# A change to a kernel

A Trainium2 kernel in Tile. Each change is traced through the code before it is run; then its result is given, and at the end why.

## The inputs

The reference program's inputs, by name, type and shape:

~~~text
L0_attn_x: float32 [4, 2048, 512]
L0_attn_mu_r: float32 [512]
L0_attn_mu_k: float32 [512]
L0_attn_mu_v: float32 [512]
L0_attn_wkv_w: float32 [512]
L0_attn_wkv_u: float32 [512]
L0_attn_Wr: float32 [512, 512]
L0_attn_Wk: float32 [512, 512]
L0_attn_Wv: float32 [512, 512]
L0_attn_Wo: float32 [512, 512]
L0_ffn_W1: float32 [2048, 512]
L0_ffn_W2: float32 [512, 2048]
L0_ffn_W3: float32 [2048, 512]
~~~

## The kernel

This version passes the check below. Parts that the changes do not touch are left out, as marked.

~~~python
from contextlib import ExitStack
import concourse.bass as bass
import concourse.tile as tile
from concourse import mybir
from concourse.bass import ds, ts
from concourse._compat import with_exitstack
F32 = mybir.dt.float32
AF = mybir.ActivationFunctionType
ALU = mybir.AluOpType
PSUM = bass.MemoryType.PSUM
DRAM = bass.MemoryType.DRAM
P = 128
H = 512
TB = 2 * H
TP = TB // P
OFF = 4
EPS = 1e-5
PP0 = -1e38
class InOrder:
    def __init__(self, tc, engine):
        self.tc, self.engine = tc, engine
    def __getattr__(self, op):
# ... lines 23 to 41 left out
):
    nc = tc.nc
    NT, C = x.shape
    F = 2 * w2.shape[1] * P
    NB = C // P
    KH = NB // 2
    NF = F // P
    NR = (NF + NB) // 2
    QR = NR // 2
    n_blocks = NT // TB
    per_batch = n_blocks // n_batch
    pe, dve, act, pool, sp = (InOrder(tc, e) for e in (nc.tensor, nc.vector, nc.scalar, nc.gpsimd, nc.sync))
    const = ctx.enter_context(tc.tile_pool(name="const", bufs=1))
    ring_a = ctx.enter_context(tc.tile_pool(name="ring_a", bufs=3))
    small = ctx.enter_context(tc.tile_pool(name="small", bufs=2))
    ps = ctx.enter_context(tc.tile_pool(name="ps", bufs=1, space=PSUM))
    dram = ctx.enter_context(tc.tile_pool(name="dram", bufs=1, space=DRAM))
    part_w = dram.tile([3 * KH + NF, P, 7, KH, P], F32, name="part_w")
    down_w = dram.tile([2, 7, KH, P, QR, P], F32, name="down_w")
    deep_w = dram.tile([5, 7, P, QR, P], F32, name="deep_w")
    stat_d = dram.tile([n_blocks, 2, TB], F32, name="stat_d")
    right = const.tile([P, 2, NR, TB], F32, name="right")
    xnT = const.tile([P, NB, OFF + TB], F32, name="xnT")
    tf = const.tile([P, 4, KH, H], F32, name="tf")
    k_sb, v_sb = (const.tile([P, NB, TB], F32, name=n) for n in ("k_sb", "v_sb"))
    pieces_w = const.tile([P, 8, QR, P], F32, name="pieces_w")
    sa, sb = (const.tile([P, OFF + TB], F32, name=n) for n in ("sa", "sb"))
    e1b, e1 = (const.tile([P, TB], F32, name=n) for n in ("e1b", "e1"))
    banks = [ps.tile([P, H], F32, name=f"bank{b}") for b in range(8)]
    turn = [0]
    NP = NF // 2
    def unit(j):
        return right[:, j // NP, j % NP, :]
    def r_of(h):
# ... lines 76 to 79 left out
        flat = pieces_w[:, 4 * (n % 2) : 4 * (n % 2) + 4].rearrange("p u q c -> p (u q c)")
# ... lines 81 to 85 left out
    def bank():
        turn[0] += 1
        return banks[(turn[0] - 1) % 8]
    x_tok = k_sb.rearrange("p b t -> p (b t)").rearrange("p (t c) -> p t c", c=C)
    spread = v_sb[:, 0:2, :]
    stage = [v_sb[:, 2 + s // 2, ts(s % 2, H)] for s in range(4)]
    u2_of = [e1b[:, ts(g, H)] for g in range(KH)]
    x22_of = [e1[:, ts(g, H)] for g in range(KH)]
    mix_of = {1: tf.rearrange("p f k t -> p (f k t)").rearrange("p (b t) -> p b t", t=TB)}
    mix_of[2], mix_of[0] = right[:, 0, 0:NB, :], right[:, 0, NB : 2 * NB, :]
    t4_of = {kind: unit(NP + n) for n, kind in enumerate((1, 2, 0))}
    vec = const.tile([P, 5, NB], F32, name="vec")
    omm = const.tile([P, 3, NB], F32, name="omm")
    weff = const.tile([P, NB], F32, name="weff")
    had_sb, eye_sb, ones = (const.tile([P, P], F32, name=n) for n in ("had_sb", "eye_sb", "ones"))
    neg_half = const.tile([P, TP], F32, name="neg_half")
    carry = const.tile([P, NB, 3], F32, name="carry")
    def load_tokens(i):
        sp.dma_start(out=x_tok, in_=x[ds(i * TB, TB), :].rearrange("(p t) c -> p t c", p=P))
    def load_channels(i, t0=0, n=TB):
        dst = xnT[:, :, OFF + t0 : OFF + t0 + n]
        sp.dma_start(out=dst, in_=xT[:, ds(i * TB + t0, n)].rearrange("(b p) t -> p b t", p=P))
    def token_statistics(key, tok):
        m = tok.shape[1]
        st = small.tile([P, TP, nc.vector.BN_STATS_DIM], F32, tag="st", name=f"st_{key}")
        mv = small.tile([P, TP, nc.vector.BN_AGGR_DIM], F32, tag="mv", name=f"mv_{key}")
        rs = small.tile([P, 2, TP], F32, tag="rs", name=f"rs_{key}")
        for t in range(m):
            dve.bn_stats(out=st[:, t, :], in_=tok[:, t, :])
        for t in range(m):
            dve.bn_aggr(out=mv[:, t, :], in_=st[:, t, :])
        dve.tensor_scalar(rs[:, 0, 0:m], mv[:, 0:m, 1], EPS, None, ALU.add)
        pool.tensor_tensor(rs[:, 0, 0:m], rs[:, 0, 0:m], neg_half[:, 0:m], ALU.pow)
        dve.scalar_tensor_tensor(rs[:, 1, 0:m], mv[:, 0:m, 0], -1.0, rs[:, 0, 0:m], ALU.mult, ALU.mult)
        return rs
    def statistics(i):
        rs = token_statistics(i, x_tok)
        sp.dma_start(out=stat_d[i].rearrange("s (p t) -> p s t", p=P), in_=rs)
        sp.dma_start(out=spread, in_=stat_d[i].unsqueeze(0).to_broadcast([P, 2, TB]))
    def token_before(i):
        if i % per_batch == 0:
            dve.memset(xnT[:, :, OFF - 1 : OFF], 0.0)
        else:
            dve.tensor_copy(xnT[:, :, OFF - 1 : OFF], xnT[:, :, OFF + TB - 1 : OFF + TB])
    def normalize():
        for b in range(NB):
            for s, op in ((0, ALU.mult), (1, ALU.add)):
                xb = xnT[:, b, OFF : OFF + TB]
                dve.tensor_tensor(xb, xb, spread[:, s, :], op)
                yield
    HT = H // P
    def load_first_tokens(t, m):
        src = x[ds(t * P, m * P), :].rearrange("(t p) c -> p t c", p=P)
        sp.dma_start(out=x_tok[:, t : t + m, :], in_=src)
    def first_statistics(half):
        return token_statistics(f"f{half}", x_tok[:, half * HT : (half + 1) * HT, :])
    def first_diagonals(half, rs):
        diag = v_sb[:, half, :].rearrange("p (s t q) -> p s t q", s=2, q=P)
        for t in range(HT):
            dve.tensor_scalar(diag[:, 0, t], eye_sb, rs[:, 0, t : t + 1], None, ALU.mult)
            act.activation(diag[:, 1, t], eye_sb, AF.Copy, scale=rs[:, 1, t : t + 1])
        return diag
    def first_spread(diag):
# ... lines 149 to 152 left out
        return pts
    def first_normalized(half, pts):
        for b in range(NB + 1):
            if b < NB:
# ... lines 157 to 160 left out
            if b:
                mix_here(1, b - 1, half * H, H)
    def mix_before(kind, b, t0=0, n=TB):
        m, before = mix_of[kind][:, b, t0 : t0 + n], xnT[:, b, OFF - 1 + t0 : OFF - 1 + t0 + n]
        act.activation(m, before, AF.Copy, scale=omm[:, kind, b : b + 1])
    def mix_here(kind, b, t0=0, n=TB):
        m, here = mix_of[kind][:, b, t0 : t0 + n], xnT[:, b, OFF + t0 : OFF + t0 + n]
        dve.scalar_tensor_tensor(m, here, vec[:, kind, b : b + 1], m, ALU.mult, ALU.add)
    def mixed_block(kind, b):
        mix_before(kind, b)
        mix_here(kind, b)
    def mixed(kind):
        for b in range(NB):
            mixed_block(kind, b)
    def load_square(i, kind):
        t = half_ring({1: 0, 2: 1, 0: 0}[kind], NB, C)
        sp.dma_start(out=t, in_=wrkv[kind])
        return t
    def projected(kind, w, h, half):
        pt = bank()
# ... lines 181 to 189 left out
    def wkv(h):
# ... lines 191 to 194 left out
        tt, stt, scan, copy = dve.tensor_tensor, dve.scalar_tensor_tensor, dve.tensor_tensor_scan, dve.tensor_copy
# ... lines 196 to 235 left out
        yield
    def quarters(m, first):
        return [m[:, kh * KH : (kh + 1) * KH, first + t * H : first + (t + 1) * H] for kh in range(2) for t in range(2)]
    def by_tile(t):
        return t.rearrange("p (k t) -> p k t", t=H)
    b11, b12, b21, b22 = quarters(xnT, OFF)
    t1, t2, t3, t4 = (tf[:, n] for n in range(4))
    def token_forms():
        sub = ALU.subtract
        pool.tensor_tensor(t1, b12, b11, sub)
        pool.tensor_tensor(t2, b22, t1, sub)
        pool.tensor_tensor(t3, b22, b12, sub)
        pool.tensor_tensor(t4, b21, t2, sub)
    def mix_forms(kind):
        m11, m12, m21, m22 = quarters(mix_of[kind], 0)
        if kind == 1:
            f1, f2 = (by_tile(s[:, OFF : OFF + TB]) for s in (sa, sb))
        else:
            slot = half_ring({2: 1, 0: 0}[kind], 2, KH, H)
            f1, f2 = slot[:, 0], slot[:, 1]
        f4 = by_tile(t4_of[kind])
        right_of[kind] = (m11, m21, m22, f1, f2, m12, f4)
        for out, x, y in ((f1, m12, m11), (f2, m22, f1), (m12, m22, m12), (f4, m21, f2)):
            dve.tensor_tensor(out, x, y, ALU.subtract)
            yield
    right_of = {"up": (b11, b21, b22, t1, t2, t3, t4)}
    def seven(key, w, right, tail, on11, on22, on12):
        m11, m21, m22, f1, f2, f3, f4 = right
        def product(pt, form, right, start):
            for b in range(KH):
                pe.matmul(
# ... lines 267 to 269 left out
        s5 = small.tile([P, H], F32, tag="s5", name=f"s5_{key}")
        pa, pf, pb, pc, pd = (bank() for _ in range(5))
# ... lines 272 to 289 left out
        sub = ALU.subtract
# ... lines 291 to 294 left out
    def forms_in(t):
        seven_forms([t[:, n] for n in range(3, 7)], *(t[:, n] for n in range(4)))
    def load_parts(i, n):
        t = ring_a.tile([P, 7, KH, P], F32, tag="a", name=f"part_{i}_{n}")
        if is_first(i, n):
            sp.dma_start(out=t[:, 0:4], in_=wpart[n])
            forms_in(t)
        else:
            sp.dma_start(out=t, in_=part_w[n])
        return t
# ... lines 305 to 309 left out
    def projected_pair(i, n, w, tail, hook):
        keep_parts(i, n, w)
        kind, g = (1, 2, 0)[n // KH], n % KH
        d11, d12, d21, d22 = (row_of(kind, mh * KH + g)[:, ts(t, H)] for mh in range(2) for t in range(2))
        def out(d, p):
            if kind == 0:
                act.activation(d, p, AF.Tanh, scale=0.5)
            else:
                act.copy(d, p)
        def on11(pa):
            out(d11, pa)
            hook()
        def on22(pa, pb, s5):
            dve.tensor_tensor(d22, pb, s5, ALU.add)
            hook()
        def on12(pc, s5):
            dve.tensor_tensor(d12, pc, s5, ALU.add)
            hook()
        pb, pc, pd = seven(f"{i}_r{n}", w, right_of[kind], tail, on11, on22, on12)
        left = [lambda: out(d21, pd)]
        if kind == 0:
            left += [lambda: out(d22, d22), lambda: out(d12, d12)]
        return left
    def up(i, j, w, tail, step):
        keep_parts(i, 3 * KH + j, w)
        h0, h1 = unit(j)[:, 0:H], unit(j)[:, H:TB]
        def on11(pa):
            act.activation(h0, pa, AF.Tanh, scale=0.5)
        def on22(pa, pb, s5):
            dve.scalar_tensor_tensor(h0, h0, 1.0, pa, ALU.add, ALU.mult)
            step()
            dve.tensor_tensor(pb, pb, s5, ALU.add)
        def on12(pc, s5):
            dve.tensor_tensor(pc, pc, s5, ALU.add)
            step()
        pb, pc, pd = seven(f"{i}_{j}", w, right_of["up"], tail, on11, on22, on12)
        return (
            lambda: act.activation(h1, pc, AF.Tanh, scale=0.5),
            lambda: dve.tensor_tensor(h0, h0, pd, ALU.mult),
            lambda: dve.scalar_tensor_tensor(h1, h1, 1.0, pc, ALU.add, ALU.mult),
            lambda: dve.tensor_tensor(h1, h1, pb, ALU.mult),
        )
# ... lines 352 to 355 left out
    def fold_products(n, m):
        left = []
        for part in (fold[a][:, ts(k, C)] for a in range(n, m) for k in range(2)):
            pt = bank()
            pe.matmul(pt, lhsT=had_sb, rhs=part, start=True, stop=True)
            left.append((part, pt))
        return left
    def fold_evict(left):
        for part, pt in left:
            act.mul(part, pt, 0.5 / float(F) ** 0.5)
    def fold_butterflies():
        at, spare = list(fold), e1
# ... lines 368 to 382 left out
        return sorted(enumerate(at), key=lambda p: p[1] is not e1)
    def down_parts(n):
        t = half_ring(n, 7, KH, P)
        if n >= NP:
            sp.dma_start(out=t[:, 0:4], in_=wo[n - NP])
        return t
    def down_forms(j, at, t):
        n, a = at[j] if j < NP else (j, None)
        def keep(form, src):
            far = down_w[n // QR, form : form + src.shape[1], :, :, n % QR, :]
            sp.dma_start(out=far.rearrange("f g p c -> p (f g) c"), in_=src.rearrange("p f g c -> p (f g) c"))
# ... lines 394 to 397 left out
        forms_in(t)
        return lambda: keep(0, t)
    PARTS = ((0, 0), (1, 0), (1, 1), (0, 1))
    DEEP = (1, 4, 6, 5, 2)
    def deep_forms(m):
        t = pieces_w[:, 0:7]
        for n, (rh, g) in enumerate(PARTS):
            sp.dma_start(out=t[:, n], in_=down_w[rh, DEEP[m], g])
        forms_in(t)
        return t
    def keep_deep(m, t):
        sp.dma_start(out=deep_w[m].rearrange("f p q c -> p f q c"), in_=t)
    def plain(form):
        return [("plain", form, PARTS[n]) for n in (0, 1, 3, 2)]
    def deep(m, *which):
        return [("deep", m, n) for n in which]
    order = (0, 1, 4, 6, 5, 3, 2)
    whole_program = [p for form in order for p in plain(form)]
    p1 = plain(0)
    program = [p1[0], p1[1], *deep(0, 0, 1), p1[2], *deep(0, 2), p1[3], *deep(0, 3, 4, 5), *deep(1, 0), *deep(0, 6)]
    for m, n in ((1, 1), (2, 0), (1, 2), (2, 1), (1, 3), (1, 4), (2, 2), (1, 5), (2, 3), (2, 4), (2, 5), (1, 6), (2, 6)):
        program += deep(m, n)
    for m, n in ((3, 0), (3, 1), (4, 0), (3, 2), (4, 1), (3, 3), (3, 4), (4, 2), (3, 5), (4, 3), (4, 4), (3, 6), (4, 5)):
        program += deep(m, n)
    p7 = plain(3)
    program += [p7[0], *deep(4, 6), *p7[1:]]
    DEEP_AT = (0, 4, 5, 6, 1, 3, 2)
    def piece(i, u):
        return pieces_w[:, (u + 4 - len(program if i else whole_program)) % 8]
    def load_piece(i, u):
        pieces = program if i else whole_program
        if u < len(pieces):
            kind, form, n = pieces[u]
            src = down_w[n[0], form, n[1]] if kind == "plain" else deep_w[form, DEEP_AT[n]]
            sp.dma_start(out=piece(i, u), in_=src)
    whole, lo, hi = slice(0, H), slice(0, H // 2), slice(H // 2, H)
    x11, x12, x22 = stage[0:2], stage[2:4], x22_of
    x21 = x11
    def quarter(kh, half, rh, cols):
        return right[:, kh, rh * QR : (rh + 1) * QR, ds(half * H + cols.start, cols.stop - cols.start)]
    def parts_of(kh, half):
        return [quarter(kh, half, rh, cols) for rh in range(2) for cols in (lo, hi)]
    def difference(out, x0, x1):
        dve.tensor_tensor(out, x0, x1, ALU.subtract)
    def differences(out, x0, x1):
        for o, p0, p1 in zip(out, x0, x1):
            difference(o, p0, p1)
    def add(slot, pt, cols=whole):
        dve.tensor_tensor(slot[:, cols], pt[:, cols], slot[:, cols], ALU.add)
    class Down:
        def __init__(self, i):
            self.i, self.u = i, 0
        def at(self, mh, g, half):
            return ts(mh * KH + g, P), ds(self.i * TB + half * H, H)
        def residual(self, slots, mh, half):
            for g in range(KH):
                c, t = self.at(mh, g, half)
                sp.dma_start(out=slots[g], in_=xT[c, t])
        def store(self, slot, mh, g, half, cols=whole):
            c, t = self.at(mh, g, half)
            sp.dma_start(out=outT[c, t][:, cols], in_=slot[:, cols])
        def product(self, what, pt, rows, cols, start=False):
            assert what == (program if self.i else whole_program)[self.u]
            load_piece(self.i, self.u + 7)
            self.u += 1
            self.matmuls(pt, self.u - 1, rows, cols, start)
        def matmuls(self, pt, u, rows, cols, start=False):
            w = piece(self.i, u)
            for n in range(QR):
# ... lines 467 to 469 left out
                )
        def plain_step(self, form, g, rh, pts, y, start=False):
            self.product(("plain", form, (rh, g)), pts[g], quarter(*y, rh, whole), whole, start and rh == 0)
        def plain_product(self, form, pts, y, then, start=False):
            for g in range(KH):
                for rh in range(2):
                    self.plain_step(form, g, rh, pts, y, start)
                then(g)
    def down_whole(i, advance, next_parts):
        d = Down(i)
        y11, y12, y21, y22 = (parts_of(kh, half) for kh in range(2) for half in range(2))
        pa, pb, pc = ([bank() for _ in range(KH)] for _ in range(3))
        s5 = [small.tile([P, H], F32, tag="s5", name=f"s5_{i}_d{g}") for g in range(KH)]
        d.residual(x11, 0, 0)
        d.plain_product(0, pa, (0, 0), lambda g: act.copy(pb[g], pa[g]), True)
        differences(y11, y12, y11)
        advance(1)
        next_parts()
        def c11(g):
            add(x11[g], pa[g])
            d.store(x11[g], 0, g, 0)
        d.plain_product(1, pa, (1, 0), c11)
        d.residual(x12, 0, 1)
        d.residual(x22, 1, 1)
        advance(8)
        d.plain_product(4, pc, (0, 0), lambda g: act.copy(s5[g], pc[g]), True)
        differences(y12, y22, y12)
        for g in range(KH):
            add(x22[g], s5[g])
        advance(4)
        d.plain_product(6, pc, (1, 1), lambda g: None)
        differences(y22, y22, y11)
        d.plain_product(5, pb, (1, 1), lambda g: act.copy(u2_of[g], pb[g]))
        differences(y21, y21, y22)
        for g in range(KH):
            add(x12[g], pc[g])
            add(x12[g], u2_of[g])
            d.store(x12[g], 0, g, 1)
        d.residual(x21, 1, 0)
        advance(3)
        def c22(g):
            add(x22[g], pb[g])
            d.store(x22[g], 1, g, 1)
        d.plain_product(3, pb, (0, 1), c22)
        advance(7)
        def c21(g):
            add(x21[g], pb[g])
            d.store(x21[g], 1, g, 0)
        d.plain_product(2, pb, (1, 0), c21)
    class Deep:
        def __init__(self, down, m, banks_of, rights, slots):
            self.m = m
            self.down, (self.a, self.b, self.f), self.q, self.t = down, banks_of, rights, slots
            self.s5 = small.tile([P, H // 2], F32, tag="s5", name=f"s5_{down.i}_d{m}")
        def clear(self):
            for pt in (self.a, self.f):
                act.activation(pt[:, lo], had_sb.unsqueeze(1).to_broadcast([P, 2, P]), AF.Copy, scale=0.0)
        def forms(self, *which):
            q11, q12, q21, q22 = self.q
            t1, t2, t3, t4 = self.t
            for n in which:
                difference(*((t1, q12, q11), (t2, q22, t1), (t3, q22, q12), (t4, q21, t2))[n])
        def step(self, *which):
            q11, q12, q21, q22 = self.q
            t1, t2, t3, t4 = self.t
            a, b, f = self.a, self.b, self.f
            for n in which:
                pt, rows, cols = (
                    (a, q11, lo), (f, t1, lo), (b, t2, hi), (a, q22, hi), (a, q21, lo), (b, t3, hi), (b, t4, lo),
                )[n]
                self.down.product(("deep", self.m, n), pt, rows, cols)
                if n == 0:
                    act.copy(b[:, hi], a[:, lo])
                elif n == 1:
                    act.copy(self.s5, f[:, lo])
                elif n == 2:
                    act.copy(a[:, hi], b[:, hi])
                elif n == 5:
                    act.copy(b[:, lo], b[:, hi])
        def onto(self, slots, *which):
            for g in which:
                add(slots[g], (self.a, self.b)[g])
                dve.tensor_tensor(slots[g][:, hi], slots[g][:, hi], self.s5, ALU.add)
    def down(i, advance, next_parts, last):
        d = Down(i)
        y11, y12, y21, y22 = (parts_of(kh, half) for kh in range(2) for half in range(2))
        pa = [bank() for _ in range(KH)]
        sets = [[bank() for _ in range(3)] for _ in range(2)]
        free = [s.rearrange("p f k c -> p (f k c)")[:, 0 : QR * (H // 2)].rearrange("p (q t) -> p q t", q=QR) for s in (
            ring_a.tile([P, 7, KH, P], F32, tag="a", name=f"right_{i}_{n}") for n in range(3))]
        k_flat, tf_flat = k_sb.rearrange("p b t -> p (b t)"), tf.rearrange("p f k t -> p (f k t)")
        in_k, in_tf = (
            [flat[:, ds(n * QR * H // 2, QR * H // 2)].rearrange("p (q t) -> p q t", q=QR) for n in range(3)]
            for flat in (k_flat, tf_flat)
        )
        d0 = Deep(d, 0, sets[0], y21, [*free, in_tf[0]])
        d1 = Deep(d, 1, sets[1], y11, [*in_k, in_tf[1]])
        d2 = Deep(d, 2, sets[0], y22, [*free, in_tf[2]])
        d3 = Deep(d, 3, sets[1], y22, [*in_k, y22[2]])
        d4 = Deep(d, 4, sets[0], y21, [*free, y21[2]])
        def forms(out, x0, x1, n):
            difference(out[n], x0[n], x1[n])
        def first(g, rh):
            d.plain_step(0, g, rh, pa, (0, 0), True)
        d.residual(x11, 0, 0)
        d.residual(x12, 0, 1)
        d.residual(x22, 1, 1)
        d0.clear()
        d0.forms(0, 1, 2, 3)
        first(0, 0)
        first(0, 1)
        d1.clear()
        add(x11[0], pa[0])
        advance(1)
        d0.step(0, 1)
        first(1, 0)
        for n in (0, 1):
            forms(y11, y12, y11, n)
        d1.forms(0)
        d0.step(2)
        for n in (0, 1):
            forms(y12, y22, y12, n)
        first(1, 1)
        add(x11[1], pa[1])
        for g in range(KH):
            act.copy(u2_of[g], pa[g])
        for n in (2, 3):
            forms(y11, y12, y11, n)
        d1.forms(1)
        d0.step(3, 4)
        d0.onto(x11, 0)
        d1.forms(2, 3)
        d0.step(5)
        d1.step(0)
        d0.step(6)
        for n in (2, 3):
            forms(y12, y22, y12, n)
        d2.forms(0)
        d0.onto(x11, 1)
        d2.clear()
        d2.forms(1)
        d1.step(1)
        d2.step(0)
        d2.forms(2, 3)
        d1.step(2)
        d2.step(1)
        d1.step(3, 4)
        for n in (0, 1):
            forms(y22, y22, y11, n)
        for g in range(KH):
            d.store(x11[g], 0, g, 0)
        d1.onto(x12, 0)
        d1.onto(x22, 0)
        d2.step(2)
        d3.forms(0)
        d1.step(5)
        advance(2)
        d2.step(3)
        forms(y22, y22, y11, 3)
        d2.step(4)
        forms(y22, y22, y11, 2)
        d2.onto(x12, 0)
        d.residual(x21, 1, 0)
        d2.step(5)
        d3.clear()
        for n in (0, 1):
            forms(y21, y21, y22, n)
        d1.step(6)
        d1.onto(x12, 1)
        d1.onto(x22, 1)
        d2.step(6)
        d2.onto(x12, 1)
        d3.step(0)
        d4.clear()
        d3.step(1)
        d3.forms(1)
        d4.forms(0)
        d4.step(0)
        for n in (3, 2):
            forms(y21, y21, y22, n)
        d3.step(2)
        d4.forms(1)
        d4.step(1)
        d3.forms(2)
        d3.step(3)
        advance(2)
        d3.step(4)
        d3.forms(3)
        d4.step(2)
        d4.forms(2)
        d3.onto(u2_of, 0)
        act.copy(pa[0], u2_of[0])
        d3.step(5)
        def c12(g):
            add(x12[g], u2_of[g])
            d.store(x12[g], 0, g, 1)
        c12(0)
        d4.step(3)
        advance(2)
        d4.step(4)
        d4.forms(3)
        d3.step(6)
        d3.onto(u2_of, 1)
        act.copy(pa[1], u2_of[1])
        c12(1)
        d4.step(5)
        d4.onto(x21, 0)
        d.plain_step(3, 0, 0, pa, (0, 1))
        advance(2)
        d4.step(6)
        d4.onto(x21, 1)
        next_parts()
        advance(7)
        def ends(pt, g, cols=whole):
            for slots, half in ((x22, 1), (x21, 0)):
                add(slots[g], pt, cols)
                d.store(slots[g], 1, g, half, cols)
        d.plain_step(3, 0, 1, pa, (0, 1))
        ends(pa[0], 0)
        if not last:
            for rh in range(2):
                d.plain_step(3, 1, rh, pa, (0, 1))
            ends(pa[1], 1)
            return
        other = sets[0][2]
        act.copy(other[:, hi], pa[1][:, hi])
        for pt, cols in ((pa[1], lo), (other, hi)):
            for rh in range(2):
                d.matmuls(pt, d.u + rh, quarter(0, 1, rh, cols), cols)
            ends(pt, 1, cols)
    pool.memset(neg_half, -0.5)
    pool.memset(ones, 1.0)
    load_first_tokens(0, 2)
    load_first_tokens(2, 2)
    sp.dma_start(out=had_sb, in_=had)
    sp.dma_start(out=eye_sb, in_=eye)
    sp.dma_start(out=vec, in_=vecs.rearrange("p (v c) -> p v c", v=5))
# ... lines 707 to 721 left out
    first_normalized(0, spread_0)
    fold_evict(left)
    diag_1 = first_diagonals(1, first_statistics(1))
    pending = {}
    for i in range(n_blocks):
        last = i + 1 == n_blocks
        if i % per_batch == 0:
            dve.memset(carry[:, :, 0:1], PP0)
            dve.memset(carry[:, :, 1:3], 0.0)
        pieces = (None for h in range(NB) for _ in wkv(h))
        def step():
            next(pieces, None)
        tail = ()
        if i == 0:
            for kind, after in ((1, 2), (2, 0), (0, None)):
                w = w_next
                if after is not None:
                    w_next = load_square(i, after)
                    if kind != 1:
                        mixed(after)
                if kind == 2:
                    token_forms()
                for n in range(2 * NB):
                    if kind == 1:
                        if n == NB - 1:
# ... lines 747 to 755 left out
                    if kind == 2 and n == 2:
                        fold_evict(fold_products(5, NP))
                        folded = fold_butterflies()
            parts = [load_parts(i, 3 * KH + n) for n in range(2)]
        else:
            def mix_chores(*kinds):
                for kind in kinds:
                    mix_before(kind, 0)
                    for b in range(NB):
                        if b + 1 < NB:
                            mix_before(kind, b + 1)
                        mix_here(kind, b)
                        yield
                    yield from mix_forms(kind)
            for kind in (1, 2) if i == 1 else (1,):
                next(pending[kind])
            chores, hooks = mix_chores(0) if i == 1 else mix_chores(2, 0), [0]
            for n in range(3 * KH):
                parts.append(load_parts(i, n + 2))
                if n == KH:
                    token_forms()
                def hook():
                    hooks[0] += 1
                    for _ in range(1 if i == 1 or hooks[0] % 3 else 2):
                        next(chores, None)
                    if hooks[0] in (9, 11, 12, 14, 15, 17, 18):
                        step()
                tail = projected_pair(i, n, parts.pop(0), tail, hook)
        for j in range(NF):
            if j + 2 < NF:
                parts.append(load_parts(i, 3 * KH + j + 2))
            if i == 0 and j <= NR:
                if j > 1:
                    keep_down()
# ... lines 790 to 792 left out
                    if j == 0:
                        keep_down()
                    t_next = down_parts(j + 1) if j + 1 < NR else None
            if i == 1 and j in (3, 5, 7, 9, 11):
                keep_deep(j // 2 - 1, t)
            if i == 1 and j in (1, 3, 5, 7, 9):
                t = deep_forms(j // 2)
            if j == NF - 1:
                for u in range(7):
                    load_piece(i, u)
            tail = up(i, j, parts.pop(0), tail, step)
        for f in tail:
            f()
        for _ in pieces:
            pass
        def next_tokens():
            token_before(i + 1)
            load_channels(i + 1)
            statistics(i + 1)
            yield
            yield from normalize()
            for kind in (1, 2) if i == 0 else (1,):
                for b in range(NB):
                    mixed_block(kind, b)
                    yield
                pending[kind] = mix_forms(kind)
                for _ in range(3):
                    next(pending[kind])
                    yield
        chores = iter(()) if last else next_tokens()
        def advance(n):
            for _ in range(n):
                next(chores, None)
        def next_parts():
            if not last:
                parts.extend(load_parts(i + 1, n) for n in range(2))
        if not last:
            load_tokens(i + 1)
        if i == 0:
            down_whole(i, advance, next_parts)
        else:
            down(i, advance, next_parts, last)
def kernel(**inputs):
    import numpy as np
    import concourse.bacc as bacc
# ... lines 838 to 840 left out
    B, T, C = x.shape
# ... lines 842 to 846 left out
    F, KH = a["ffn_W1"].shape[0], C // P // 2
    def square(w):
        return w.T.reshape(C // P, P, C).transpose(1, 0, 2)
    def parts(w_t):
        return w_t.reshape(2, KH, P, -1)
    w1, w3 = (parts(a["ffn_" + n].T).reshape(2, KH, P, F // P, P) for n in ("W1", "W3"))
# ... lines 853 to 871 left out
    args = {
        n: nc.dram_tensor(n, v.shape, mybir.dt.from_np(v.dtype), kind="ExternalInput").ap() for n, v in arrays.items()
    }
    out = nc.dram_tensor("out", (C, B * T), F32, kind="ExternalOutput").ap()
# ... lines 876 to 880 left out
~~~

## The check

Each version is built for the chip and then run in the instruction-level simulator with its race detector on. The run must end, and the outputs must be finite and agree with the reference within bounds. A version can fail by a data race, a semaphore race, a deadlock, NaN or inf, wrong values, a read of memory that it has not written, or a refusal by the build. The simulator fills memory that was never written with NaN and refuses most reads of bytes that still belong to an earlier tile. Tile gives a tile its slot at its first write; tiles of one tag take their slots in the order in which the code first writes them, while other ready work may be reordered; a deadlock over slots is found when the kernel is built.

## Change 1, to the kernel above

~~~diff
--- before.py
+++ after.py
@@ -1,4 +1,5 @@
 from contextlib import ExitStack
+from itertools import chain
 import concourse.bass as bass
 import concourse.tile as tile
 from concourse import mybir
@@ -58,7 +59,7 @@
     dram = ctx.enter_context(tc.tile_pool(name="dram", bufs=1, space=DRAM))
     part_w = dram.tile([3 * KH + NF, P, 7, KH, P], F32, name="part_w")
     down_w = dram.tile([2, 7, KH, P, QR, P], F32, name="down_w")
-    deep_w = dram.tile([5, 7, P, QR, P], F32, name="deep_w")
+    deep_w = dram.tile([6, 7, P, QR, P], F32, name="deep_w")
     stat_d = dram.tile([n_blocks, 2, TB], F32, name="stat_d")
     right = const.tile([P, 2, NR, TB], F32, name="right")
     xnT = const.tile([P, NB, OFF + TB], F32, name="xnT")
@@ -86,14 +87,16 @@
     def bank():
         turn[0] += 1
         return banks[(turn[0] - 1) % 8]
-    x_tok = k_sb.rearrange("p b t -> p (b t)").rearrange("p (t c) -> p t c", c=C)
+    k_flat, v_flat = (t.rearrange("p b t -> p (b t)") for t in (k_sb, v_sb))
+    tf_flat = tf.rearrange("p f k t -> p (f k t)")
+    x_first, x_tok = (flat.rearrange("p (t c) -> p t c", c=C) for flat in (k_flat, tf_flat))
     spread = v_sb[:, 0:2, :]
     stage = [v_sb[:, 2 + s // 2, ts(s % 2, H)] for s in range(4)]
     u2_of = [e1b[:, ts(g, H)] for g in range(KH)]
     x22_of = [e1[:, ts(g, H)] for g in range(KH)]
-    mix_of = {1: tf.rearrange("p f k t -> p (f k t)").rearrange("p (b t) -> p b t", t=TB)}
-    mix_of[2], mix_of[0] = right[:, 0, 0:NB, :], right[:, 0, NB : 2 * NB, :]
-    t4_of = {kind: unit(NP + n) for n, kind in enumerate((1, 2, 0))}
+    mix_of = {1: tf_flat.rearrange("p (b t) -> p b t", t=TB), 2: right[:, 0, 0:NB, :], 0: right[:, 0, NB : 2 * NB, :]}
+    mix_later = {1: right[:, 0, NB : 2 * NB, :], 2: right[:, 1, 0:NB, :], 0: right[:, 1, NB : 2 * NB, :]}
+    t4_of = {kind: unit(1 + n) for n, kind in enumerate((1, 2, 0))}
     vec = const.tile([P, 5, NB], F32, name="vec")
     omm = const.tile([P, 3, NB], F32, name="omm")
     weff = const.tile([P, NB], F32, name="weff")
@@ -119,9 +122,25 @@
         dve.scalar_tensor_tensor(rs[:, 1, 0:m], mv[:, 0:m, 0], -1.0, rs[:, 0, 0:m], ALU.mult, ALU.mult)
         return rs
     def statistics(i):
-        rs = token_statistics(i, x_tok)
+        sums = small.tile([P, 2, TP], F32, tag="sums", name=f"sums_{i}")
+        rs = small.tile([P, 2, TP], F32, tag="rs", name=f"rs_{i}")
+        mean = small.tile([P, TP], F32, tag="mean", name=f"mean_{i}")
+        for t in range(TP):
+            tok = x_tok[:, t, :]
+            act.activation(tok, tok, AF.Copy, accum_out=sums[:, 0, t : t + 1])
+            yield
+        pool.tensor_scalar(mean, sums[:, 0, :], -1.0 / C, None, ALU.mult)
+        for t in range(TP):
+            tok = x_tok[:, t, :]
+            act.activation(tok, tok, AF.Square, bias=mean[:, t : t + 1], accum_out=sums[:, 1, t : t + 1])
+            if t + 1 < TP:
+                yield
+        pool.tensor_scalar(rs[:, 0, :], sums[:, 1, :], 1.0 / C, EPS, ALU.mult, ALU.add)
+        pool.tensor_tensor(rs[:, 0, :], rs[:, 0, :], neg_half, ALU.pow)
+        pool.tensor_tensor(rs[:, 1, :], mean, rs[:, 0, :], ALU.mult)
         sp.dma_start(out=stat_d[i].rearrange("s (p t) -> p s t", p=P), in_=rs)
         sp.dma_start(out=spread, in_=stat_d[i].unsqueeze(0).to_broadcast([P, 2, TB]))
+        yield
     def token_before(i):
         if i % per_batch == 0:
             dve.memset(xnT[:, :, OFF - 1 : OFF], 0.0)
@@ -136,9 +155,9 @@
     HT = H // P
     def load_first_tokens(t, m):
         src = x[ds(t * P, m * P), :].rearrange("(t p) c -> p t c", p=P)
-        sp.dma_start(out=x_tok[:, t : t + m, :], in_=src)
+        sp.dma_start(out=x_first[:, t : t + m, :], in_=src)
     def first_statistics(half):
-        return token_statistics(f"f{half}", x_tok[:, half * HT : (half + 1) * HT, :])
+        return token_statistics(f"f{half}", x_first[:, half * HT : (half + 1) * HT, :])
     def first_diagonals(half, rs):
         diag = v_sb[:, half, :].rearrange("p (s t q) -> p s t q", s=2, q=P)
         for t in range(HT):
@@ -240,12 +259,10 @@
         return t.rearrange("p (k t) -> p k t", t=H)
     b11, b12, b21, b22 = quarters(xnT, OFF)
     t1, t2, t3, t4 = (tf[:, n] for n in range(4))
-    def token_forms():
-        sub = ALU.subtract
-        pool.tensor_tensor(t1, b12, b11, sub)
-        pool.tensor_tensor(t2, b22, t1, sub)
-        pool.tensor_tensor(t3, b22, b12, sub)
-        pool.tensor_tensor(t4, b21, t2, sub)
+    def token_forms(eng):
+        for out, x, y in ((t1, b12, b11), (t2, b22, t1), (t3, b22, b12), (t4, b21, t2)):
+            eng.tensor_tensor(out, x, y, ALU.subtract)
+            yield
     def mix_forms(kind):
         m11, m12, m21, m22 = quarters(mix_of[kind], 0)
         if kind == 1:
@@ -398,7 +415,7 @@
         forms_in(t)
         return lambda: keep(0, t)
     PARTS = ((0, 0), (1, 0), (1, 1), (0, 1))
-    DEEP = (1, 4, 6, 5, 2)
+    DEEP = (1, 4, 6, 5, 2, 3)
     def deep_forms(m):
         t = pieces_w[:, 0:7]
         for n, (rh, g) in enumerate(PARTS):
@@ -415,12 +432,12 @@
     whole_program = [p for form in order for p in plain(form)]
     p1 = plain(0)
     program = [p1[0], p1[1], *deep(0, 0, 1), p1[2], *deep(0, 2), p1[3], *deep(0, 3, 4, 5), *deep(1, 0), *deep(0, 6)]
-    for m, n in ((1, 1), (2, 0), (1, 2), (2, 1), (1, 3), (1, 4), (2, 2), (1, 5), (2, 3), (2, 4), (2, 5), (1, 6), (2, 6)):
-        program += deep(m, n)
-    for m, n in ((3, 0), (3, 1), (4, 0), (3, 2), (4, 1), (3, 3), (3, 4), (4, 2), (3, 5), (4, 3), (4, 4), (3, 6), (4, 5)):
-        program += deep(m, n)
-    p7 = plain(3)
-    program += [p7[0], *deep(4, 6), *p7[1:]]
+    for m, *which in (
+        (1, 1), (5, 0), (1, 2), (5, 4), (2, 0), (1, 3, 4), (5, 1), (2, 1), (5, 2), (1, 5), (2, 2), (5, 3), (1, 6),
+        (2, 3, 4), (5, 5), (2, 5), (5, 6), (3, 0), (2, 6), (3, 1), (4, 0), (3, 2), (4, 1), (3, 3, 4), (4, 4, 2), (3, 5),
+        (4, 5), (3, 6), (4, 3, 6),
+    ):
+        program += deep(m, *which)
     DEEP_AT = (0, 4, 5, 6, 1, 3, 2)
     def piece(i, u):
         return pieces_w[:, (u + 4 - len(program if i else whole_program)) % 8]
@@ -475,7 +492,7 @@
                 for rh in range(2):
                     self.plain_step(form, g, rh, pts, y, start)
                 then(g)
-    def down_whole(i, advance, next_parts):
+    def down_whole(i, chores, next_parts):
         d = Down(i)
         y11, y12, y21, y22 = (parts_of(kh, half) for kh in range(2) for half in range(2))
         pa, pb, pc = ([bank() for _ in range(KH)] for _ in range(3))
@@ -483,20 +500,20 @@
         d.residual(x11, 0, 0)
         d.plain_product(0, pa, (0, 0), lambda g: act.copy(pb[g], pa[g]), True)
         differences(y11, y12, y11)
-        advance(1)
+        chores.start()
         next_parts()
+        chores.statistics(2 * TP)
         def c11(g):
             add(x11[g], pa[g])
             d.store(x11[g], 0, g, 0)
         d.plain_product(1, pa, (1, 0), c11)
         d.residual(x12, 0, 1)
         d.residual(x22, 1, 1)
-        advance(8)
         d.plain_product(4, pc, (0, 0), lambda g: act.copy(s5[g], pc[g]), True)
         differences(y12, y22, y12)
         for g in range(KH):
             add(x22[g], s5[g])
-        advance(4)
+        chores.tokens(6)
         d.plain_product(6, pc, (1, 1), lambda g: None)
         differences(y22, y22, y11)
         d.plain_product(5, pb, (1, 1), lambda g: act.copy(u2_of[g], pb[g]))
@@ -506,23 +523,23 @@
             add(x12[g], u2_of[g])
             d.store(x12[g], 0, g, 1)
         d.residual(x21, 1, 0)
-        advance(3)
+        chores.tokens(2)
         def c22(g):
             add(x22[g], pb[g])
             d.store(x22[g], 1, g, 1)
         d.plain_product(3, pb, (0, 1), c22)
-        advance(7)
+        chores.tokens(4)
+        chores.mix()
         def c21(g):
             add(x21[g], pb[g])
             d.store(x21[g], 1, g, 0)
         d.plain_product(2, pb, (1, 0), c21)
     class Deep:
-        def __init__(self, down, m, banks_of, rights, slots):
+        def __init__(self, down, m, banks_of, rights, slots, s5):
             self.m = m
-            self.down, (self.a, self.b, self.f), self.q, self.t = down, banks_of, rights, slots
-            self.s5 = small.tile([P, H // 2], F32, tag="s5", name=f"s5_{down.i}_d{m}")
-        def clear(self):
-            for pt in (self.a, self.f):
+            self.down, (self.a, self.b, self.f), self.q, self.t, self.s5 = down, banks_of, rights, slots, s5
+        def clear(self, which=("a", "f")):
+            for pt in (getattr(self, n) for n in which):
                 act.activation(pt[:, lo], had_sb.unsqueeze(1).to_broadcast([P, 2, P]), AF.Copy, scale=0.0)
         def forms(self, *which):
             q11, q12, q21, q22 = self.q
@@ -546,31 +563,50 @@
                     act.copy(a[:, hi], b[:, hi])
                 elif n == 5:
                     act.copy(b[:, lo], b[:, hi])
-        def onto(self, slots, *which):
-            for g in which:
-                add(slots[g], (self.a, self.b)[g])
-                dve.tensor_tensor(slots[g][:, hi], slots[g][:, hi], self.s5, ALU.add)
-    def down(i, advance, next_parts, last):
+        def onto(self, g, *slots, cols=(whole,)):
+            for slot in slots:
+                for c in cols:
+                    add(slot[g], (self.a, self.b)[g], c)
+                    if c != lo:
+                        dve.tensor_tensor(slot[g][:, hi], slot[g][:, hi], self.s5, ALU.add)
+    def down(i, chores, next_parts, last):
         d = Down(i)
         y11, y12, y21, y22 = (parts_of(kh, half) for kh in range(2) for half in range(2))
         pa = [bank() for _ in range(KH)]
         sets = [[bank() for _ in range(3)] for _ in range(2)]
-        free = [s.rearrange("p f k c -> p (f k c)")[:, 0 : QR * (H // 2)].rearrange("p (q t) -> p q t", q=QR) for s in (
-            ring_a.tile([P, 7, KH, P], F32, tag="a", name=f"right_{i}_{n}") for n in range(3))]
-        k_flat, tf_flat = k_sb.rearrange("p b t -> p (b t)"), tf.rearrange("p f k t -> p (f k t)")
-        in_k, in_tf = (
-            [flat[:, ds(n * QR * H // 2, QR * H // 2)].rearrange("p (q t) -> p q t", q=QR) for n in range(3)]
-            for flat in (k_flat, tf_flat)
-        )
-        d0 = Deep(d, 0, sets[0], y21, [*free, in_tf[0]])
-        d1 = Deep(d, 1, sets[1], y11, [*in_k, in_tf[1]])
-        d2 = Deep(d, 2, sets[0], y22, [*free, in_tf[2]])
-        d3 = Deep(d, 3, sets[1], y22, [*in_k, y22[2]])
-        d4 = Deep(d, 4, sets[0], y21, [*free, y21[2]])
-        def forms(out, x0, x1, n):
-            difference(out[n], x0[n], x1[n])
+        def slot(flat, n=0):
+            return flat[:, ds(n * QR * H // 2, QR * H // 2)].rearrange("p (q t) -> p q t", q=QR)
+        free = [
+            slot(ring_a.tile([P, 7, KH, P], F32, tag="a", name=f"right_{i}_{n}").rearrange("p f k c -> p (f k c)"))
+            for n in range(3)
+        ]
+        in_k, in_tf = ([slot(flat, n) for n in range(3)] for flat in (k_flat, tf_flat))
+        s5 = [small.tile([P, H], F32, tag="s5", name=f"s5_{i}_d{n}") for n in range(2)]
+        s5 = [s[:, cols] for s in s5 for cols in (lo, hi)]
+        d0 = Deep(d, 0, sets[0], y21, [*free, in_k[2]], s5[0])
+        d1 = Deep(d, 1, sets[1], y11, [slot(v_flat), *in_k[0:2], in_tf[0]], s5[2])
+        d2 = Deep(d, 2, sets[0], y22, [*free, in_tf[1]], s5[1])
+        d5 = Deep(d, 5, (*pa, sets[1][2]), y12, [y12[0], in_tf[2], y12[1], y12[2]], s5[3])
+        d3 = Deep(d, 3, sets[1], y22, [*in_k, y22[2]], s5[0])
+        d4 = Deep(d, 4, sets[0], y21, [*free, y21[2]], s5[1])
+        def sums(out, x0, x1, *which):
+            for n in which:
+                difference(out[n], x0[n], x1[n])
+        def t1(*which):
+            sums(y11, y12, y11, *which)
+        def t2(*which):
+            sums(y22, y22, y11, *which)
+        def t3(*which):
+            sums(y12, y22, y12, *which)
+        def t4(*which):
+            sums(y21, y21, y22, *which)
         def first(g, rh):
             d.plain_step(0, g, rh, pa, (0, 0), True)
+        def with_u2(g):
+            for slots, mh, half in ((x12, 0, 1), (x22, 1, 1), (x21, 1, 0)):
+                add(slots[g], u2_of[g])
+                if slots is not x21:
+                    d.store(slots[g], mh, g, half)
         d.residual(x11, 0, 0)
         d.residual(x12, 0, 1)
         d.residual(x22, 1, 1)
@@ -579,124 +615,122 @@
         first(0, 0)
         first(0, 1)
         d1.clear()
+        chores.start()
         add(x11[0], pa[0])
-        advance(1)
         d0.step(0, 1)
         first(1, 0)
-        for n in (0, 1):
-            forms(y11, y12, y11, n)
+        chores.statistics(4)
+        t1(0, 1)
         d1.forms(0)
         d0.step(2)
-        for n in (0, 1):
-            forms(y12, y22, y12, n)
+        chores.statistics(2)
+        t3(0, 1)
         first(1, 1)
+        chores.statistics(4)
         add(x11[1], pa[1])
         for g in range(KH):
             act.copy(u2_of[g], pa[g])
-        for n in (2, 3):
-            forms(y11, y12, y11, n)
+        t1(2, 3)
         d1.forms(1)
-        d0.step(3, 4)
-        d0.onto(x11, 0)
+        d0.step(3)
+        chores.statistics(1)
+        d0.step(4)
+        chores.statistics(2)
+        d0.onto(0, x11)
         d1.forms(2, 3)
         d0.step(5)
+        chores.statistics(1)
         d1.step(0)
         d0.step(6)
-        for n in (2, 3):
-            forms(y12, y22, y12, n)
-        d2.forms(0)
-        d0.onto(x11, 1)
+        chores.statistics(1)
+        t3(2, 3)
+        d0.onto(1, x11)
+        d5.clear("a")
         d2.clear()
-        d2.forms(1)
+        d2.forms(0, 1)
         d1.step(1)
-        d2.step(0)
-        d2.forms(2, 3)
+        chores.statistics(1)
+        d5.step(0)
+        d5.forms(0)
         d1.step(2)
-        d2.step(1)
-        d1.step(3, 4)
-        for n in (0, 1):
-            forms(y22, y22, y11, n)
         for g in range(KH):
             d.store(x11[g], 0, g, 0)
-        d1.onto(x12, 0)
-        d1.onto(x22, 0)
+        d5.step(4)
+        d5.forms(1)
+        d2.forms(2, 3)
+        d2.step(0)
+        d5.forms(2)
+        d1.step(3)
+        d5.forms(3)
+        d1.step(4)
+        d.residual(x21, 1, 0)
+        d5.clear("f")
+        d1.onto(0, x12, x22)
+        d5.step(1)
+        t2(0, 1)
+        d2.step(1)
+        chores.tokens(3)
+        d5.step(2)
+        d1.step(5)
         d2.step(2)
+        chores.tokens(2)
+        d5.step(3)
+        d5.onto(0, x22, x21)
+        d1.step(6)
+        d1.onto(1, x12, x22)
+        d2.step(3)
+        t2(3)
+        d2.step(4)
+        t2(2)
+        d2.onto(0, x12)
         d3.forms(0)
-        d1.step(5)
-        advance(2)
-        d2.step(3)
-        forms(y22, y22, y11, 3)
-        d2.step(4)
-        forms(y22, y22, y11, 2)
-        d2.onto(x12, 0)
-        d.residual(x21, 1, 0)
+        d5.step(5)
         d2.step(5)
+        t4(0, 1)
+        d5.step(6)
+        d5.onto(1, x22, x21)
         d3.clear()
-        for n in (0, 1):
-            forms(y21, y21, y22, n)
-        d1.step(6)
-        d1.onto(x12, 1)
-        d1.onto(x22, 1)
+        d3.forms(1)
+        d3.step(0)
         d2.step(6)
-        d2.onto(x12, 1)
-        d3.step(0)
+        d2.onto(1, x12)
         d4.clear()
+        d4.forms(0)
         d3.step(1)
-        d3.forms(1)
-        d4.forms(0)
         d4.step(0)
-        for n in (3, 2):
-            forms(y21, y21, y22, n)
+        t4(3, 2)
         d3.step(2)
         d4.forms(1)
         d4.step(1)
         d3.forms(2)
         d3.step(3)
-        advance(2)
+        d4.forms(2)
+        chores.tokens(2)
         d3.step(4)
         d3.forms(3)
-        d4.step(2)
-        d4.forms(2)
-        d3.onto(u2_of, 0)
-        act.copy(pa[0], u2_of[0])
-        d3.step(5)
-        def c12(g):
-            add(x12[g], u2_of[g])
-            d.store(x12[g], 0, g, 1)
-        c12(0)
-        d4.step(3)
-        advance(2)
         d4.step(4)
         d4.forms(3)
+        d4.step(2)
+        d3.onto(0, u2_of)
+        with_u2(0)
+        d3.step(5)
+        chores.tokens(5)
+        d4.step(5)
+        next_parts()
+        chores.mix()
         d3.step(6)
-        d3.onto(u2_of, 1)
-        act.copy(pa[1], u2_of[1])
-        c12(1)
-        d4.step(5)
-        d4.onto(x21, 0)
-        d.plain_step(3, 0, 0, pa, (0, 1))
-        advance(2)
+        d3.onto(1, u2_of)
+        with_u2(1)
+        d4.step(3)
+        d4.onto(0, x21)
+        d.store(x21[0], 1, 0, 0)
+        if last:
+            d4.onto(1, x21, cols=(hi,))
+            d.store(x21[1], 1, 1, 0, hi)
         d4.step(6)
-        d4.onto(x21, 1)
-        next_parts()
-        advance(7)
-        def ends(pt, g, cols=whole):
-            for slots, half in ((x22, 1), (x21, 0)):
-                add(slots[g], pt, cols)
-                d.store(slots[g], 1, g, half, cols)
-        d.plain_step(3, 0, 1, pa, (0, 1))
-        ends(pa[0], 0)
-        if not last:
-            for rh in range(2):
-                d.plain_step(3, 1, rh, pa, (0, 1))
-            ends(pa[1], 1)
-            return
-        other = sets[0][2]
-        act.copy(other[:, hi], pa[1][:, hi])
-        for pt, cols in ((pa[1], lo), (other, hi)):
-            for rh in range(2):
-                d.matmuls(pt, d.u + rh, quarter(0, 1, rh, cols), cols)
-            ends(pt, 1, cols)
+        left_over = lo if last else whole
+        d4.onto(1, x21, cols=(left_over,))
+        d.store(x21[1], 1, 1, 0, left_over)
     pool.memset(neg_half, -0.5)
     pool.memset(ones, 1.0)
     load_first_tokens(0, 2)
@@ -722,7 +756,29 @@
     first_normalized(0, spread_0)
     fold_evict(left)
     diag_1 = first_diagonals(1, first_statistics(1))
-    pending = {}
+    def order_of(i):
+        rkv, (first, *rest) = range(3 * KH), range(3 * KH, 3 * KH + NF)
+        return [first, *rest] if i == 0 else [first, *rkv, *rest]
+    class Chores:
+        def __init__(self, i):
+            self.i = i
+            self.of_statistics, self.of_tokens = statistics(i), chain(normalize(), token_forms(dve))
+        def start(self):
+            if self.i < n_blocks:
+                token_before(self.i)
+                load_channels(self.i)
+        def do(self, pieces, n):
+            if self.i < n_blocks:
+                for _ in range(n):
+                    next(pieces)
+        def statistics(self, n):
+            self.do(self.of_statistics, n)
+        def tokens(self, n):
+            self.do(self.of_tokens, n)
+        def mix(self):
+            mix_of.update(mix_later)
+            for b in range(NB if self.i < n_blocks else 0):
+                mix_before(1, b)
     for i in range(n_blocks):
         last = i + 1 == n_blocks
         if i % per_batch == 0:
@@ -731,6 +787,11 @@
         pieces = (None for h in range(NB) for _ in wkv(h))
         def step():
             next(pieces, None)
+        def group(n):
+            order = order_of(i)
+            if n + 2 < len(order):
+                parts.append(load_parts(i, order[n + 2]))
+            return parts.pop(0)
         tail = ()
         if i == 0:
             for kind, after in ((1, 2), (2, 0), (0, None)):
@@ -740,7 +801,8 @@
                     if kind != 1:
                         mixed(after)
                 if kind == 2:
-                    token_forms()
+                    for _ in token_forms(pool):
+                        pass
                 for n in range(2 * NB):
                     if kind == 1:
                         if n == NB - 1:
@@ -756,7 +818,7 @@
                     if kind == 2 and n == 2:
                         fold_evict(fold_products(5, NP))
                         folded = fold_butterflies()
-            parts = [load_parts(i, 3 * KH + n) for n in range(2)]
+            parts = [load_parts(i, n) for n in order_of(i)[:2]]
         else:
             def mix_chores(*kinds):
                 for kind in kinds:
@@ -767,23 +829,23 @@
                         mix_here(kind, b)
                         yield
                     yield from mix_forms(kind)
-            for kind in (1, 2) if i == 1 else (1,):
-                next(pending[kind])
-            chores, hooks = mix_chores(0) if i == 1 else mix_chores(2, 0), [0]
+            for b in range(NB):
+                mix_here(1, b)
+            k_forms = mix_forms(1)
+            tail = up(i, 0, group(0), tail, lambda: next(k_forms))
+            for _ in k_forms:
+                pass
+            chores, hooks = mix_chores(2, 0), [0]
             for n in range(3 * KH):
-                parts.append(load_parts(i, n + 2))
-                if n == KH:
-                    token_forms()
                 def hook():
                     hooks[0] += 1
-                    for _ in range(1 if i == 1 or hooks[0] % 3 else 2):
+                    for _ in range(1 if hooks[0] % 3 else 2):
                         next(chores, None)
-                    if hooks[0] in (9, 11, 12, 14, 15, 17, 18):
+                    if hooks[0] in (5, 6, 8, 11, 12, 13, 14, 15, 17):
                         step()
-                tail = projected_pair(i, n, parts.pop(0), tail, hook)
-        for j in range(NF):
-            if j + 2 < NF:
-                parts.append(load_parts(i, 3 * KH + j + 2))
+                tail = projected_pair(i, n, group(1 + n), tail, hook)
+        for j in range(0 if i == 0 else 1, NF):
+            w = group(j if i == 0 else 3 * KH + j)
             if i == 0 and j <= NR:
                 if j > 1:
                     keep_down()
@@ -793,45 +855,27 @@
                     if j == 0:
                         keep_down()
                     t_next = down_parts(j + 1) if j + 1 < NR else None
-            if i == 1 and j in (3, 5, 7, 9, 11):
+            if i == 1 and j in (3, 5, 7, 9, 11, 13):
                 keep_deep(j // 2 - 1, t)
-            if i == 1 and j in (1, 3, 5, 7, 9):
+            if i == 1 and j in (1, 3, 5, 7, 9, 11):
                 t = deep_forms(j // 2)
             if j == NF - 1:
                 for u in range(7):
                     load_piece(i, u)
-            tail = up(i, j, parts.pop(0), tail, step)
+            tail = up(i, j, w, tail, step)
         for f in tail:
             f()
         for _ in pieces:
             pass
-        def next_tokens():
-            token_before(i + 1)
-            load_channels(i + 1)
-            statistics(i + 1)
-            yield
-            yield from normalize()
-            for kind in (1, 2) if i == 0 else (1,):
-                for b in range(NB):
-                    mixed_block(kind, b)
-                    yield
-                pending[kind] = mix_forms(kind)
-                for _ in range(3):
-                    next(pending[kind])
-                    yield
-        chores = iter(()) if last else next_tokens()
-        def advance(n):
-            for _ in range(n):
-                next(chores, None)
         def next_parts():
             if not last:
-                parts.extend(load_parts(i + 1, n) for n in range(2))
+                parts.extend(load_parts(i + 1, n) for n in order_of(i + 1)[:2])
         if not last:
             load_tokens(i + 1)
         if i == 0:
-            down_whole(i, advance, next_parts)
+            down_whole(i, Chores(i + 1), next_parts)
         else:
-            down(i, advance, next_parts, last)
+            down(i, Chores(i + 1), next_parts, last)
 def kernel(**inputs):
     import numpy as np
     import concourse.bacc as bacc
~~~

### Trace

1. Diff, in order.
 - `chain` is imported. `deep_w` goes from 5 to 6 in DRAM.
 - `x_first` stays in `k_sb`; `x_tok` moves to `tf`. `mix_later` and a new `t4_of` are views of `right`.
 - `statistics` becomes a generator on ACT and Pool, with tags `sums`, `rs`, `mean`.
 - `token_forms(eng)` becomes a generator. `DEEP` gains form 3; `program` is rewritten.
 - `down_whole` and `down` take a `Chores` object. A sixth `Deep` (`d5`) uses `pa` and `sets[1][2]`. `s5` is two tiles cut into four halves.
 - `order_of` and `group` put up-part 0 first from block 1 on. The `step()` hooks move. `next_tokens` goes.

2. Sizes. `stage[0:2]` serves `KH` slots, so KH=2, NB=4, C=512. Three `in_k` slots of QR*256 must fit 4096, so QR is at most 5; six deep forms with keeps at j=13 fit NF=16, NP=8, NR=10, QR=5.
 SBUF bytes per partition, rounded to 32: right 81920, xnT 16448, tf 16384, k and v 32768, pieces 20480, sa and sb 8256, e1b and e1 8192, the small constants 1824, ring_a 21504, s5 4096, st 384 (statistics width taken as 6), mv 128, rs 128. That is 212512. `sums` adds 128 and `mean` 64: 212704. The Trainium skill gives about 208 KiB usable. The printed tiles fit by about 100 bytes; left-out lines could hold more, but they are unchanged.

3. Do the generators run the right number of times? `statistics` yields 8 times in the first pass, 7 in the second, once at the end: 16. `down_whole` asks for `2 * TP` = 16; `down` asks 4+2+4+1+2+1+1+1 = 16. Tokens: 8 normalize steps and 4 forms make 12; `down_whole` asks 6+2+4, `down` 3+2+2+5. No StopIteration, nothing left undone. For `n_blocks` the generators never start.

4. Statistics arithmetic. Sum times -1/C gives minus the mean; Square with that bias accumulates the centred squares; times 1/C plus EPS, to the power -0.5. `rs[:,1]` is minus mean times rstd. All eight columns of each `sums` row are written before Pool reads them. Operands are SBUF, legal for Pool and ACT; the skill's ScalarE page lists a pointer bias and an accumulator output.

5. Is `x_tok` overwritten too soon in `down`? `in_tf[0]` is elements 0..1279, tokens 0 to 2. `d1.forms(2, 3)` comes after call 13, whose second pass has finished token 4. `in_tf[2]` (2560..3839, tokens 5 to 7) is written by `d5.forms(1)` and `in_tf[1]` by `d2.forms(2, 3)`, both after call 16. Closed.

6. `spread` is v_flat 0..2047 and `d1`'s t1 is `slot(v_flat)`, 0..1279. Call 16 issues the spread DMA. t1's readers are `d1.forms(1)` and `d1.step(1)`; the text reads `d1.step(1)` then `chores.statistics(1)`, so Tile orders the DMA after the read. `stage` begins at 2048. Disjoint.

7. Program against calls, since `product` asserts equality. Calls after d0 6: d1 1, d5 0, d1 2, d5 4, d2 0, d1 3 4, d5 1, d2 1, d5 2, d1 5, d2 2, d5 3, d1 6, d2 3 4, d5 5, d2 5, d5 6, d3 0, d2 6, d3 1, d4 0, d3 2, d4 1, d3 3 4, d4 4 2, d3 5, d4 5, d3 6, d4 3 6. The list matches entry by entry; 4+42=46 pieces. `deep_forms` fills form 5 at j=11, it is kept at j=13, and loads start at j=15.

8. In-place right operands. `d5.step(0)` reads y12[0] before `d5.forms(0)` overwrites it; `d5.step(4)` reads y12[2] before `d5.forms(3)`. d2's forms precede `t2(0, 1)`; `d2.step(3)` precedes `t2(3)`, and `d2.step(4)` precedes `t2(2)`. `t4(3, 2)` reads y22[2] before `d3.forms(3)` replaces it. `d3.forms(0)` replaces in_k[0] after `d1.step(2)`, and `d3.forms(1)` in_k[1] after `d1.step(5)`. Token forms write all of `tf` after `d2.step(6)`, `d1.step(6)` and d5's last use. Every one holds.

9. PSUM. pa is read into x11[0], x11[1] and `u2_of` before `d5.clear("a")`. d5.f is d1.f, cleared after `d1.step(1)` copied it to s5[2]; d5 has s5[3]. Bits: pa had full-width `start=True` products, and ACT writes do not change the written bits on the skill's PSUM page, so zero data plus set bits accumulates. The set banks' earlier products are in `seven`, partly left out. d4's order 0,1,4,2,5,3,6 is sound: step 2 copies b hi to a hi before step 5 changes b, and step 3 then adds. On the last block b hi is final after step 5, so the early hi store is right.

10. Sum of products: x11 gets M0+M1, x12 M4+M6+u2, x22 M4+M3+u2, x21 M3+M2+u2, with u2 = M0+M5, as in `down_whole`. `with_u2` stores x12 and x22 only after their d1, d2 and d5 parts.

11. Slots. `next_parts` takes ring slots after `d4.step(5)`, the last read of `free`. The two s5 tiles are first written by `d0.step(1)` then `d1.step(1)`, the tile() order. d3 and d4 reuse halves after `d0.onto(1, x11)` and `d2.onto(1, x12)`. No cycle.

12. `chores.mix()` writes right[:, 0, 4:8] while d3.step(6), d4.step(3) and d4.step(6) remain; they read y22[2], y21[3], y21[2], all in right[:, 1]. In `down_whole` only form 2 on (1,0) remains. In the next block unit 0, t4 rows 1 to 3, mix 1 rows 4 to 7 of half 0 and the other mixes in half 1 are disjoint.

13. `order_of(1)` is 6, 0..5, 7..21; `group(1+n)` gives n and `group(6+j)` gives 6+j. `mix_chores` gives 8 steps by hook 6 and 16 by hook 12, before kinds 2 and 0 start.

14. Is `step()` at hook 5 too early for wkv? k row 0 is complete at hook 3, v row 0 only at hook 9. Pieces 1 to 3 now run at 5, 6, 8, so they must need only k (a running maximum seeded by PP0 would). `sa` and `sb` hold kind 1's f1 and f2; on22 adds `s5` and `pb`, so f1 and f2 products probably precede it. wkv is left out, so this stays undecided, not a finding.

15. Weighing: no printed line fails. The riskiest visible new access is `spread` over d1's t1, closed by `d1.step(1)` preceding call 16. The remaining doubt is wrong values from the earlier wkv steps, then the tight SBUF total. A pass is forecast.

Verdict before the run: it passes the check (chance of passing: 79 in 100).

### Result

The version passed the check. It also gave the right result on a Trainium2 chip.

## Why change 1 passed

A near version deadlocked:

~~~text
DeadlockException: Deadlock detected!
Tile s5_1_d1_2266 (needed by I-2477, InstTensorCopy from kernel.py::26) is waiting for a slot of tag 's5' of pool 'small' (bufs=2); all of that tag's slots are held by s5_1_d0_2263, s5_1_d1_2265.
If the tiles on a line above must be live at the same time, raise bufs= for their tag or give some of them another tag.
  line 918, in kernel: with tile.TileContext(nc) as tc:
~~~

From that version to this one:

~~~diff
--- before.py
+++ after.py
@@ -96,5 +96,5 @@
     x22_of = [e1[:, ts(g, H)] for g in range(KH)]
     mix_of = {1: tf_flat.rearrange("p (b t) -> p b t", t=TB), 2: right[:, 0, 0:NB, :], 0: right[:, 0, NB : 2 * NB, :]}
-    mix_later = {1: right[:, 1, 0:NB, :], 2: right[:, 0, NB : 2 * NB, :], 0: right[:, 1, NB : 2 * NB, :]}
+    mix_later = {1: right[:, 0, NB : 2 * NB, :], 2: right[:, 1, 0:NB, :], 0: right[:, 1, NB : 2 * NB, :]}
     t4_of = {kind: unit(1 + n) for n, kind in enumerate((1, 2, 0))}
     vec = const.tile([P, 5, NB], F32, name="vec")
@@ -582,5 +582,6 @@
         ]
         in_k, in_tf = ([slot(flat, n) for n in range(3)] for flat in (k_flat, tf_flat))
-        s5 = [small.tile([P, H], F32, tag="s5", name=f"s5_{i}_d{n}")[:, cols] for n in range(2) for cols in (lo, hi)]
+        s5 = [small.tile([P, H], F32, tag="s5", name=f"s5_{i}_d{n}") for n in range(2)]
+        s5 = [s[:, cols] for s in s5 for cols in (lo, hi)]
         d0 = Deep(d, 0, sets[0], y21, [*free, in_k[2]], s5[0])
         d1 = Deep(d, 1, sets[1], y11, [slot(v_flat), *in_k[0:2], in_tf[0]], s5[2])
@@ -642,5 +643,5 @@
         d1.step(0)
         d0.step(6)
-        chores.statistics(2)
+        chores.statistics(1)
         t3(2, 3)
         d0.onto(1, x11)
@@ -649,4 +650,5 @@
         d2.forms(0, 1)
         d1.step(1)
+        chores.statistics(1)
         d5.step(0)
         d5.forms(0)
@@ -713,7 +715,7 @@
         with_u2(0)
         d3.step(5)
-        next_parts()
         chores.tokens(5)
         d4.step(5)
+        next_parts()
         chores.mix()
         d3.step(6)
~~~

The place that could break most easily is the `s5` storage shared by six `Deep` objects under a tag with `bufs=2`. The passing text makes exactly two tiles, `s5 = [small.tile([P, H], F32, tag="s5", name=f"s5_{i}_d{n}") for n in range(2)]`, and only then slices them: `s5 = [s[:, cols] for s in s5 for cols in (lo, hi)]`. Each tile holds two halves; `d0.step(1)` and `d1.step(1)` first write the two tiles.

The near version put `small.tile` inside the loop over `cols`, so it made four tiles. Their order gives `s5_1_d0_2263` to d0 and d3, `s5_1_d1_2265` to d1, and `s5_1_d1_2266` to d5. When `d5.step(1)` reaches `act.copy(self.s5, f[:, lo])`, likely I-2477, both slots are held, as the message says. The first tile still has d3 to serve. The second is read by `d1.onto(1, x12, x22)`, which the code places after `d5.onto(0, x22, x21)` on the vector engine, and that one needs d5's `s5`. Nothing can free a slot.

The deciding rule comes from the message: tiles of one tag live together may not exceed `bufs`. The build stopped, so no chip run of the near version exists.

The trace in hindsight. The forecast was right. Step 11 decided it: two `s5` tiles, first written by `d0.step(1)` and then `d1.step(1)`, with d3 and d4 reusing halves after `d0.onto(1, x11)` and `d2.onto(1, x12)`. Step 1 had counted two tiles cut into four halves. Step 15 ranked the `spread` write over d1's t1 as riskier.

Recounting confirms the 16 statistics calls, 12 token calls, 46 pieces and 212704 bytes.

Step 14 rested on the left-out `wkv` and a guess about when the f1 and f2 products run; the pass and the right chip result settle that doubt and the tight SBUF total for this build.

To carry over. When several users share slices of a small-`bufs` tag, count how many times the comprehension calls `tile()`, and follow the third first write to the last reader of each slot already held. Slicing inside the allocating loop makes a new tile per slice.
